# A change to a kernel

A Trainium2 kernel in raw Bass. Each change is traced through the code before it is run; then its result is given, and at the end why.

## The inputs

From the reference program:

~~~python
kernel_name = 'mk_adj_preln_d4_adj_r2_d3ea9e'
~~~

The reference program's inputs, by name, type and shape:

~~~text
x: float32 [8, 1024, 256]
adj: float32 [8, 1024, 1024]
L0_gnn_Wq_w: float32 [256, 256]
L0_gnn_Wq_b: float32 [256]
L0_gnn_Wk_w: float32 [256, 256]
L0_gnn_Wk_b: float32 [256]
L0_gnn_Wv_w: float32 [256, 256]
L0_gnn_Wv_b: float32 [256]
L1_gnn_w: float32 [256, 256]
L2_gnn_W: float32 [256, 512]
L3_gnn_Wv: float32 [256, 256]
L3_gnn_bv: float32 [256]
L3_gnn_aw: float32 [512, 1]
L3_gnn_ab: float32 [1]
L3_gnn_Wk: float32 [3, 256, 256]
L3_gnn_bk: float32 [3, 256]
~~~

## The kernel

This version passes the check below. Parts that the changes do not touch are left out, as marked.

~~~python
from contextlib import ExitStack
import concourse.bass as bass
from concourse import mybir
F32 = mybir.dt.float32
F32R = mybir.dt.float32r
ALU = mybir.AluOpType
ACT = mybir.ActivationFunctionType
P = 128
B, N, D = 8, 1024, 256
NB = N // P
FB = D // P
CH = 512
# ... lines 13 to 15 left out
RW = D + 2
ACCS = 4
S_BANK = 4
HRING = 3
# ... lines 20 to 22 left out
LNS = 4 * NB
# ... lines 24 to 28 left out
BLOCKS_PE = "O4 T0 O5 T1 J0 O6 T2 J1 T3 J2 O7 T4 J3 T5 J4 F0 T6 J5 F1 T7 J6 F2 J7 F3 F4 F5 F6 F7"
BLOCKS_ACT = "N0 H0 N1 N2 H1 R0 N3 H2 R1 N4 H3 R2 N5 H4 R3 N6 H5 R4 H6 R5 N7 H7 R6 R7"
BLOCKS_DVE = ("X0 S0 X1 S1 X2 S2 H0 X3 S3 H1 X4 S4 R0 H2 R1 X5 S5 H3 X6 S6 R2 H4 R3 X7 S7 H5 R4 H6 R5 "
              "H7 R6 R7 Q0")
WEIGHTS_PE = ("O4 T0 O5 T1 J0 O6 T2 J1 I0 T3 J2 T4 I1 O7 J3 I2 T5 I3 G0 J4 G1 T6 J5 I4 T7 J6 G2 I5 J7 "
              "G3 I6 G4 I7 G5 V0 G6 V1 V2 V3 G7 V4 V5 V6 V7")
WEIGHTS_ACT = ("N0 H0 N1 N2 H1 R0 N3 H2 R1 N4 H3 R2 N5 H4 R3 N6 C0 N7 H5 G0 R4 H6 E0 H7 G1 R5 R6 E1 W0 "
               "G2 R7 E2 C1 W1 G3 E3 G4 W2 E4 G5 W3 E5 W4 E6 G6 W5 E7 W6 G7 W7 K0 K1 K2 K3")
WEIGHTS_DVE = ("X0 S0 X1 S1 X2 S2 H0 X3 S3 H1 X4 S4 R0 H2 R1 X5 S5 H3 X6 S6 R2 H4 X7 S7 R3 L0 H5 R4 H6 "
               "L1 H7 P0 R5 R6 L2 P1 R7 W0 L3 P2 W1 L4 P3 W2 L5 P4 W3 L6 P5 W4 L7 D0 Y0 Y1 Y2 Y3 P6 W5 "
               "P7 W6 W7")
WEIGHTS_POOL = "N0 N1 N2 N3 N4 N5 N6 N7 S0 S1 S2 S3 S4 K4 K5 K6 K7 S5 S6 S7 B0 B1"
# ... lines 41 to 54 stand in the diff
        def sb(name, shape, dt=F32):
            return ctx.enter_context(nc.sbuf_tensor(name, shape, dt))
        def sem(name):
            return ctx.enter_context(nc.semaphore(name))
        KB = 1024
        base = -(-nc.sbuf_base // 32) * 32
        sb("slab", [P, 124 * KB // 4])
        def at(name, shape, dt, off):
            return nc.alloc_sbuf_tensor_at(name, shape, dt, offset=base + off)
        a_hi = at("a_hi", [P, NB, N], F32R, 0)
        a_lo = at("a_lo", [P, NB, N], F32R, 32 * KB)
        a_work = at("a_work", [P, NB, N], F32, 32 * KB)
        t_hi = at("t_hi", [P, FB, N], F32R, 64 * KB)
        t_lo = at("t_lo", [P, FB, N], F32R, 72 * KB)
        terms = at("terms", [P, 7, BPC, D], F32, 64 * KB)
        G1, OWN = 0, 5
        si8 = at("si8", [P, N], F32, 72 * KB)
        r3 = at("r3", [P, R3_RING, D + 2], F32, 80 * KB)
        p_hi = at("p_hi", [P, RING, CH], F32R, 80 * KB)
        p_lo = at("p_lo", [P, RING, CH], F32R, 86 * KB)
# ... lines 75 to 82 stand in the diff
        wk2_raw = at("wk2_raw", [P, FB, D], F32, 110 * KB)
# ... lines 84 to 90 stand in the diff
        ab_raw = at("ab_raw", [P, 1], F32, 23 * KB + 128)
        bb = at("bb", [P, 2, FB], F32, 23 * KB + 160)
        aws = at("aws", [P, FB], F32, 23 * KB + 192)
        ones = at("ones", [P, P], F32, 24 * KB)
        bk_two = at("bk_two", [P, D], F32, 123 * KB)
        x_in = sb("x_in", [P, NB, D])
        x = at("x", [P, NB, D], F32, 108 * KB)
        r_hi = [sb(f"r{k}_hi", [P, NB, RW], F32R) for k in range(2)]
        r_lo = [sb("r0_lo", [P, NB, D], F32R), at("r1_lo", [P, NB, D], F32R, 116 * KB)]
        adj_in = sb("adj_in", [P, 2, 2, CH])
        wm = [sb(f"wm_{s}", [P, FB, D], F32R) for s in ("hi", "lo")]
        wv = [sb(f"wv_{s}", [P, FB, RW], F32R) for s in ("hi", "lo")]
        w1 = [sb(f"w1_{s}", [P, FB, D], F32R) for s in ("hi", "lo")]
        w2 = [sb(f"w2_{s}", [P, FB, 2 * D], F32R) for s in ("hi", "lo")]
        wk2 = [sb(f"wk2_{s}", [P, FB, RW], F32R) for s in ("hi", "lo")]
        wk10 = [sb(f"wk10_{s}", [P, FB, 2 * D], F32R) for s in ("hi", "lo")]
        bv_row = sb("bv_row", [P, D])
# ... lines 108 to 117 left out
        minus_half = sb("minus_half", [P, 1])
        tc = sb("tc", [P, FB])
        g0 = sb("g0", [P, 1])
        s0 = sb("s0", [P, 1])
        g = sb("g", [P, NB])
        sj8 = sb("sj8", [P, NB])
        sj2 = sb("sj2", [P, NB])
        den = sb("den", [P, NB])
# ... lines 126 to 133 stand in the diff
        adj_loaded = [sem("adj_loaded0"), sem("adj_loaded1")]
        setup_v, setup_p, setup_pe = sem("setup_v"), sem("setup_p"), sem("setup_pe")
        bn_done, mv_done = sem("bn_done"), sem("mv_done")
        ve_done, rstd_done, nmr_done = sem("ve_done"), sem("rstd_done"), sem("nmr_done")
        xb_done = sem("xb_done")
        h_done, hthi_done = sem("h_done"), sem("hthi_done")
        tr_done = sem("tr_done")
        htlo_done = sem("htlo_done")
        pj_done, rhi_done, rlo_done = sem("pj_done"), sem("rhi_done"), sem("rlo_done")
        tp_done, thi_done, tlo_done = sem("tp_done"), sem("thi_done"), sem("tlo_done")
        s_done, exp_done, mul_done = sem("s_done"), sem("exp_done"), sem("mul_done")
        phi_done, plo_done, pv_done = sem("phi_done"), sem("plo_done"), sem("pv_done")
        ahi_done, alo_done = sem("ahi_done"), sem("alo_done")
        res_done, res_read = sem("res_done"), sem("res_read")
        den_done, rden_done, x2_done, out_done = sem("den_done"), sem("rden_done"), sem("x2_done"), sem("out_done")
        si_done, si_read = sem("si_done"), sem("si_read")
        leaky_done, e3_done = sem("leaky_done"), sem("e3_done")
        mul3_done, whi_done, wlo_done = sem("mul3_done"), sem("whi_done"), sem("wlo_done")
# ... lines 152 to 167 stand in the diff
                return (6, 7)[j % 2]
            return 6 if j % 2 == 0 or (l == 1 and j < BPC) else 4
        def last_use(bank, l, j):
            q = l * NB + j
            return next((p + 1 for p in range(q - 1, -1, -1) if bank(*divmod(p, NB)) == bank(l, j)), 0)
        T_BANKS = (7, 5, 7, 5)
        T_FIRST = (0, 1, 0, 1)
        SI_BANKS = (0, 1)
        GH_BANKS = (2, 3, 7, 6, 5, 4, 7, 6)
        NEXT = 4
# ... lines 178 to 181 left out
        def blk(j):
            return slice(j * P, (j + 1) * P)
# ... lines 184 to 188 left out
        def halves(w):
            return w.rearrange("(a p) n -> p a n", p=P)
        block = ctx.enter_context(nc.Block())
        @block.sync
        def _(sp):
            def load_x(i):
                sp.dma_start(x_in[:], x_d[i].rearrange("(j p) d -> p j d", p=P)).then_inc(x_loaded, 16)
            def load_adj(i, s):
                c, pair_of = s % 8 // 4, s % 4
                src = adjT_d[i].rearrange("(a m p) n -> a p m n", m=2, p=P)[pair_of][:, :, chunk(c)]
                sp.dma_start(adj_in[:, s % 2], src).then_inc(adj_loaded[s % 2], 16)
            def freed(i, s):
                if s <= 9:
                    sp.wait_ge(mul_done, i * NT + 2 * (s - 1))
                    sp.wait_ge(alo_done, i * NV + s - 1)
                else:
                    sp.wait_ge(mul3_done, i * NV + s - 9)
            def graph(i, more):
# ... lines 207 to 209 left out
                sp.wait_ge(res_read, i * RES + L1)
# ... lines 211 to 217 left out
                        freed(i, s)
                        load_adj(i + 1, s - 16)
                for j, end in ((0, 4), (4, 8)) if more else ((0, 4), (4, 6), (6, 7), (7, 8)):
                    store(i, j, end)
            def store(i, j, end):
                sp.wait_ge(out_done, i * NB + end)
                sp.dma_start(out_d[i].rearrange("(j p) d -> p j d", p=P)[:, j:end],
                             x[:, j:end]).then_inc(stored, 16)
# ... lines 226 to 233 stand in the diff
            ):
                sp.dma_start(dst, src).then_inc(w_more_loaded, 16)
            for i in range(B):
                graph(i, i + 1 < B)
            sp.wait_ge(stored, 16 * (1 + 2 * (B - 1) + 4))
        @block.gpsimd
        def _(pool):
            gp = nc.gpsimd
            gp.memset(ident[:], 0.0).then_inc(setup_p, 1)
            gp.memset(minus_half[:], -0.5).then_inc(setup_p, 1)
            pool.wait_ge(setup_p, 2)
            gp.affine_select(out=ident[:], in_=ident[:], compare_op=ALU.not_equal, fill=1.0, base=0,
                             pattern=[[-1, P]], channel_multiplier=1).then_inc(setup_p, 1)
            def rstds(i, l, j):
                q = l * NB + j + 1
                pool.wait_ge(mv_done, i * LNS + q)
                gp.tensor_scalar(ve[:, j:j + 1], mv[:, j, 1:2], LN_EPS, 1.0, ALU.add, ALU.mult).then_inc(ve_done, 1)
                pool.wait_ge(ve_done, i * LNS + q)
                gp.tensor_tensor(rstd[:, j:j + 1], ve[:, j:j + 1], minus_half[:], ALU.pow).then_inc(rstd_done, 1)
                pool.wait_ge(rstd_done, i * LNS + q)
                gp.tensor_scalar(nmr[:, j:j + 1], mv[:, j, 0:1], rstd[:, j:j + 1], -1.0,
                                 ALU.mult, ALU.mult).then_inc(nmr_done, 1)
            def own3(i, c):
                pool.wait_ge(g1_done, i * NB + (c + 1) * BPC)
                gp.tensor_tensor(terms[:, OWN + c], terms[:, OWN + c],
                                 bk_row[:].unsqueeze(1).broadcast_to([P, BPC, D]), ALU.add).then_inc(own_done, 1)
            def split_g(i, j):
                pool.wait_ge(ghi_done, i * NB + j + 1)
                gp.tensor_tensor(r_lo[0][:, j, 0:D], term(G1, j), r_hi[0][:, j, 0:D].bitcast(F32),
                                 ALU.subtract).then_inc(glo_late_done, 1)
            def rstds_first(k):
# ... lines 265 to 267 left out
                gp.tensor_scalar(ve[:, n], mv[:, n, 1], LN_EPS, 1.0, ALU.add, ALU.mult).then_inc(ve_done, count)
                gp.tensor_scalar(neg[:, n], mv[:, n, 0], -1.0, 1.0, ALU.mult, ALU.mult).then_inc(neg_done, count)
                pool.wait_ge(ve_done, k.stop)
                gp.tensor_tensor(rstd[:, n], ve[:, n], minus_half[:].broadcast_to([P, count]),
                                 ALU.pow).then_inc(rstd_done, count)
                pool.wait_ge(neg_done, k.stop)
                pool.wait_ge(rstd_done, k.stop)
                gp.tensor_tensor(nmr[:, n], neg[:, n], rstd[:, n], ALU.mult).then_inc(nmr_done, count)
            rstds_first(range(0, 2))
            rstds_first(range(2, 4))
            rstds_first(range(4, 8))
            steps = [3]
            def link(ins):
# ... lines 281 to 291 stand in the diff
                if k == 0:
                    assert steps[0] == SETUP_WV
# ... lines 294 to 305 stand in the diff
                    rstds(i, 1, j)
                for j in range(NB):
                    rstds(i, 2, j)
                for what, j in WEIGHTS_POOL.split():
                    if what == "S":
                        if i + 1 < B:
                            rstds(i, NEXT, int(j))
                    else:
                        {"N": lambda i, j: rstds(i, 3, j), "B": own3, "K": split_g}[what](i, int(j))
        @block.scalar
        def _(act):
# ... lines 317 to 326 stand in the diff
                q = l * NB + j + 1
                act.wait_ge(nmr_done, i * LNS + q)
                if q > HRING:
                    act.wait_ge(tr_done, i * LNS + q - HRING)
                src = x_in if l in (0, NEXT) else x
                sc.activation(h[:, (q - 1) % HRING], src[:, j], ACT.Relu, bias=nmr[:, j:j + 1],
                              scale=rstd[:, j:j + 1]).then_inc(h_done, 1)
            def ht(i, l, j):
                act.wait_ge(tr_done, i * LNS + l * NB + j + 1)
                sc.copy(ht_hi[:, :, blk(j)],
                        ps[:, tr_bank(l, j), 0:D].rearrange("p (a n) -> p a n", a=FB)).then_inc(hthi_done, 1)
            def right(i, l, j):
                k = l % 2
                act.wait_ge(pj_done, i * LNS + l * NB + j + 1)
                if l == 2:
                    sc.copy(term(OWN, j), ps[:, pj_bank(l, j), D:2 * D])
                if l == 3:
                    if j >= R3_RING:
                        act.wait_ge(rlo_done, i * LNS + l * NB + j - R3_RING + 1)
                        act.wait_ge(sj_done, i * NB + j - R3_RING + 1)
                        act.wait_ge(si_done, i * NB + j - R3_RING + 1)
                    sc.copy(r3[:, j % R3_RING], ps[:, pj_bank(l, j), 0:D + 2]).then_inc(r3_done, 1)
                    sc.activation(esi[:, j:j + 1], ps[:, pj_bank(l, j), D + 1:D + 2], ACT.Exp,
                                  scale=-0.2).then_inc(esi_done, 1)
                sc.copy(r_hi[k][:, j, 0:D], ps[:, pj_bank(l, j), 0:D]).then_inc(rhi_done, 1)
            def adj_hi(i, v):
                mb, n = pair(v)
                act.wait_ge(adj_loaded[v % 2], i * 128 + 16 * (v // 2 + 1))
                sc.copy(a_hi[:, mb, n], adj_in[:, v % 2]).then_inc(ahi_done, 1)
# ... lines 356 to 362 stand in the diff
                              bias=tc[:, db:db + 1]).then_inc(thi_done, 1)
            def weighed(i, t):
                c, m = divmod(t, NB)
                if m == NB - 1:
                    act.wait_ge(res_done, i * RES + (c + 1) * BPC)
                else:
                    act.wait_ge(pv_done, i * (NT - 2) + t - c + 1)
            def expo(i, t):
                m = t % NB
                if t < NB:
                    act.wait_ge(rlo_done, i * LNS + t + 1)
# ... lines 374 to 376 left out
                sc.activation(p_work[:, t % RING], ps[:, S_BANK + t % 2], ACT.Exp,
# ... lines 378 to 381 left out
            def si_copy(i, c):
                act.wait_ge(si_done, i * NB + (c + 1) * BPC)
                sc.mul(si8[:, chunk(c)], ps[:, SI_BANKS[c]], 0.8).then_inc(si_read, 1)
# ... lines 385 to 395 left out
            def g1_copy(i, k):
                act.wait_ge(gh_done, i * NB + k + 1)
                sc.copy(terms[:, k // BPC:k // BPC + OWN + 1:OWN, k % BPC],
                        ps[:, GH_BANKS[k]].rearrange("p (a n) -> p a n", a=2)).then_inc(g1_done, 1)
            def g_split(i, j):
                act.wait_ge(res_read, i * RES + L3A + j + 1)
                sc.copy(r_hi[0][:, j, 0:D], term(G1, j)).then_inc(ghi_done, 1)
            AFTER = {9: [(norm, 0)], 10: [(norm, 1), (norm, 2)], 11: [(ht, 0)],
                     12: [(ht, 1), (right, 0), (norm, 3)], 13: [(ht, 2), (right, 1)],
                     14: [(ht, 3), (right, 2)], 15: [(right, 3)]}
            steps = {"N": norm, "H": ht, "R": right, "C": lambda i, l, c: si_copy(i, c),
                     "E": lambda i, l, v: exp3(i, v),
                     "W": lambda i, l, v: w_split(i, v), "G": lambda i, l, k: g1_copy(i, k),
# ... lines 409 to 418 stand in the diff
                    if t + 1 < NT:
                        expo(i, t + 1)
                    if t == 0:
                        right(i, 0, 2)
                    p_split(i, t)
                    if t % 2 == 1 and t + 1 < NT:
                        adj_hi(i, (t + 1) // 2)
                    if t < 5:
                        right(i, 0, t + 3)
                    for what, j in AFTER.get(t, ()):
                        what(i, 1, j)
                for l, order in ((1, TAIL_ACT), (2, BLOCKS_ACT), (3, WEIGHTS_ACT)):
                    for what, j in order.split():
                        steps[what](i, l, int(j))
                for what, j in LAST_ACT.split():
                    if what == "K" or i + 1 < B:
                        steps[what](i, NEXT, int(j))
        @block.vector
        def _(dve):
            ve_ = nc.vector
            steps = [0]
            def link(ins):
                steps[0] += 1
                ins.then_inc(setup_v, 1)
                dve.wait_ge(setup_v, steps[0])
            def split(w, dst, src):
                link(ve_.tensor_copy(dst(w[0]), src))
                link(ve_.tensor_tensor(dst(w[1]), src, dst(w[0]).bitcast(F32), ALU.subtract))
            for k in range(2):
                ve_.memset(r_hi[k][:, :, D:D + 1].bitcast(F32), 1.0)
                link(ve_.memset(r_hi[k][:, :, D + 1:RW].bitcast(F32), 0.0))
            for w in wv:
                link(ve_.memset(w[:, :, D:RW].bitcast(F32), 0.0))
            link(ve_.memset(ones[:], 1.0))
            def stats(i, l, j):
# ... lines 454 to 456 left out
                elif l == NEXT:
                    if j == 0:
                        dve.wait_ge(x_loaded, i * 16 + 16)
                elif l == 3:
# ... lines 461 to 463 left out
                src = x_in if l in (0, NEXT) else x
                ve_.bn_stats(bn[:, j], src[:, j]).then_inc(bn_done, 1)
                dve.wait_ge(bn_done, i * LNS + q)
                ve_.bn_aggr(mv[:, j], bn[:, j]).then_inc(mv_done, 1)
            def ht(i, l, j):
                dve.wait_ge(hthi_done, i * LNS + l * NB + j + 1)
                ve_.tensor_tensor(ht_lo[:, :, blk(j)], ps[:, tr_bank(l, j), 0:D].rearrange("p (a n) -> p a n", a=FB),
                                  ht_hi[:, :, blk(j)].bitcast(F32), ALU.subtract).then_inc(htlo_done, 1)
            def right(i, l, j):
                k = l % 2
                dve.wait_ge(rhi_done, i * LNS + l * NB + j + 1)
                last = ps[:, pj_bank(l, j), D:D + 1]
                if l == 0:
                    ve_.tensor_scalar(g[:, j:j + 1], last, g0[:], None, ALU.add)
                ve_.tensor_tensor(r_lo[k][:, j, 0:D], ps[:, pj_bank(l, j), 0:D],
                                  r_hi[k][:, j, 0:D].bitcast(F32), ALU.subtract).then_inc(rlo_done, 1)
            def right3(i, j):
                dve.wait_ge(r3_done, i * NB + j + 1)
                last = r3[:, j % R3_RING, D:D + 1]
                ve_.tensor_scalar(sj8[:, j:j + 1], last, s0[:], 0.8, ALU.add, ALU.mult)
                ve_.tensor_scalar(sj2[:, j:j + 1], last, s0[:], 0.2, ALU.add, ALU.mult).then_inc(sj_done, 1)
                dve.wait_ge(rhi_done, i * LNS + 3 * NB + j + 1)
                ve_.tensor_tensor(r_lo[1][:, j, 0:D], r3[:, j % R3_RING, 0:D], r_hi[1][:, j, 0:D].bitcast(F32),
                                  ALU.subtract).then_inc(rlo_done, 1)
            def res0(i, j):
                dve.wait_ge(res_done, i * RES + L0 + j + 1)
                if j in ENDS:
                    k, n = slice(j, ENDS[j]), list(ENDS).index(j)
                    dve.wait_ge(res_done, i * RES + L0 + k.stop)
                    ve_.reciprocal(rden[:, k], ps[:, bank_of(k), D]).then_inc(rden_done, 1)
# ... lines 494 to 497 left out
                dve.wait_ge(xb_done, i * NB + j + 1)
                ve_.scalar_tensor_tensor(out=x[:, j], in0=ps[:, j % ACCS, 0:D], scalar=rden[:, j:j + 1],
                                         in1=x_in[:, j], op0=ALU.mult, op1=ALU.add).then_inc(res_read, 1)
            def res1(i, j):
                dve.wait_ge(res_done, i * RES + L1 + j + 1)
                ve_.tensor_scalar(den[:, j:j + 1], ps[:, j % ACCS, D:D + 1], DEG_EPS, None,
                                  ALU.max).then_inc(den_done, 1)
                ve_.tensor_tensor(x[:, j], ps[:, j % ACCS, 0:D], x[:, j], ALU.add).then_inc(res_read, 1)
            def divide2(i, _):
                dve.wait_ge(den_done, i * DEN + NB)
                ve_.reciprocal(rden[:], den[:]).then_inc(rden_done, 1)
            def res2(i, j):
# ... lines 510 to 512 left out
                ve_.scalar_tensor_tensor(out=u[:, j % 2], in0=ps[:, j % ACCS, 0:D], scalar=rden[:, j:j + 1],
                                         in1=term(OWN, j), op0=ALU.mult, op1=ALU.add).then_inc(res_read, 1)
                dve.wait_ge(res_read, i * RES + L2 + j + 1)
                ve_.scalar_tensor_tensor(out=x[:, j], in0=u[:, j % 2], scalar=0.0, in1=x[:, j],
                                         op0=ALU.max, op1=ALU.add).then_inc(x2_done, 1)
            def divide(i, j):
                k, n = slice(j, ENDS[j]), list(ENDS).index(j)
                dve.wait_ge(res_done, i * RES + L3A + k.stop)
                dve.wait_ge(esi_done, i * NB + k.stop)
                ve_.scalar_tensor_tensor(out=den[:, k], in0=esi[:, k], scalar=SUM_EPS, in1=ps[:, bank_of(k), D],
                                         op0=ALU.mult, op1=ALU.add).then_inc(den_done, 1)
# ... lines 524 to 526 left out
            def res3a(i, j):
                ve_.scalar_tensor_tensor(out=term(G1, j), in0=ps[:, j % ACCS, 0:D], scalar=rden[:, j:j + 1],
                                         in1=term(G1, j), op0=ALU.mult, op1=ALU.add).then_inc(res_read, 1)
# ... lines 530 to 533 left out
            def res3b(i, j):
                dve.wait_ge(res_done, i * RES + L3B + j + 1)
                dve.wait_ge(own_done, i * 2 + j // BPC + 1)
                ve_.scalar_tensor_tensor(out=u[:, j % 2], in0=ps[:, j % ACCS, 0:D], scalar=rden[:, j:j + 1],
                                         in1=term(OWN, j), op0=ALU.mult, op1=ALU.add).then_inc(res_read, 1)
                dve.wait_ge(res_read, i * RES + L3B + j + 1)
                ve_.scalar_tensor_tensor(out=x[:, j], in0=u[:, j % 2], scalar=0.0, in1=x[:, j],
                                         op0=ALU.max, op1=ALU.add).then_inc(out_done, 1)
            def adj_loads(i, s):
                dve.wait_ge(adj_loaded[s % 2], i * 128 + 16 * (s // 2 + 1))
            def product(i, t):
# ... lines 545 to 549 left out
                ve_.tensor_tensor(p_work[:, t % RING], p_work[:, t % RING], adj, ALU.mult).then_inc(mul_done, 1)
# ... lines 551 to 561 left out
            def product3(i, v):
# ... lines 563 to 565 left out
                ve_.tensor_tensor(a_work[:, mb, n], a_work[:, mb, n], adj_in[:, v % 2],
                                  ALU.mult).then_inc(mul3_done, 1)
            def leaky(i, v):
# ... lines 569 to 571 left out
                for m in range(mb.start, mb.stop):
                    ve_.tensor_scalar(a_work[:, m, n], si8[:, n], sj8[:, m:m + 1], 0.0,
                                      ALU.add, ALU.max).then_inc(leaky_done, 1)
# ... lines 575 to 578 left out
                                  ALU.subtract).then_inc(wlo_done, 1)
            AFTER = {8: [(stats, 0)], 9: [(stats, 1), (stats, 2)], 10: [(stats, 3)], 11: [(ht, 0)],
                     12: [(ht, 1), (right, 0)], 13: [(ht, 2), (right, 1)], 14: [(ht, 3), (right, 2)],
                     15: [(right, 3)]}
            def t_split(i, l, v):
                db, c = v % 2, v // 2
                dve.wait_ge(thi_done, i * 4 + l + v + 1)
                bank = (T_FIRST if (i, l) == (0, 0) else T_BANKS)[v]
# ... lines 587 to 616 stand in the diff
                right(i, 0, 1)
                product(i, 0)
                right(i, 0, 2)
                for t in range(NT):
                    if t + 1 < NT:
                        product(i, t + 1)
                    p_split(i, t)
                    if t < 5:
                        right(i, 0, t + 3)
# ... lines 626 to 630 left out
                    for what, j in AFTER.get(t, ()):
                        what(i, 1, j)
                for l, res, order in ((1, res0, TAIL_DVE), (2, res1, BLOCKS_DVE), (3, res2, WEIGHTS_DVE)):
                    steps = {"X": res, "S": lambda i, j: stats(i, l, j), "H": lambda i, j: ht(i, l, j),
                             "R": right3 if l == 3 else lambda i, j: right(i, l, j), "L": leaky, "P": product3, "W": w_split, "Q": divide2, "D": divide, "Y": res3a}
                    for what, j in order.split():
                        steps[what](i, int(j))
                for what, j in LAST_DVE.split():
                    if what in "SHt" and i + 1 == B:
                        continue
                    {"K": split_g, "D": divide, "Y": res3a, "X": res3b, "S": lambda i, j: stats(i, NEXT, j),
                     "H": lambda i, j: ht(i, NEXT, j), "t": lambda i, v: t_split(i, NEXT, v)}[what](i, int(j))
        @block.tensor
        def _(pe):
            mm = nc.tensor.matmul
# ... lines 646 to 667 stand in the diff
                mm(out[:, 0:b_lo.shape[-1]], a_hi_, b_lo, start=False, stop=False)
                return mm(out, a_lo_, b_hi, start=False, stop=last)
            def tr(i, l, j):
                q = l * NB + j
                if (i, q) == (0, 0):
                    pe.wait_ge(setup_p, 3)
                pe.wait_ge(h_done, i * LNS + q + 1)
                if last_use(tr_bank, l, j):
                    pe.wait_ge(htlo_done, i * LNS + last_use(tr_bank, l, j))
                for fb in range(FB):
                    last = nc.tensor.transpose(ps[:, tr_bank(l, j), blk(fb)], h[:, q % HRING, blk(fb)], ident[:])
                last.then_inc(tr_done, 1)
            def pj(i, l, j):
                q = l * NB + j
# ... lines 682 to 691 stand in the diff
                elif last_use(pj_bank, l, j):
                    pe.wait_ge(rlo_done, i * LNS + last_use(pj_bank, l, j))
                if l == 1 and j == 0:
                    pe.wait_ge(setup_v, SETUP_V)
                    pe.wait_ge(setup_p, SETUP_P)
                for fb in range(FB):
                    last = three(ps[:, pj_bank(l, j), 0:width], ht_hi[:, fb, blk(j)], ht_lo[:, fb, blk(j)],
                                 w[0][:, fb], w[1][:, fb], fb == 0, fb == FB - 1)
                last.then_inc(pj_done, 1)
            def agg(i, a, m, j, wait=None):
# ... lines 702 to 706 left out
                last = three(ps[:, j % ACCS, 0:width], a_hi[:, m, blk(j)], a_lo[:, m, blk(j)],
                             r_hi[k][:, m, 0:width], r_lo[k][:, m, 0:D], m == 0, m == NB - 1)
                if m == NB - 1:
                    last.then_inc(res_done, 1)
            def group(i, a, m):
                if a == L3B:
                    pe.wait_ge(glo_late_done, i * BPC + m - BPC + 1)
                else:
                    pe.wait_ge(rlo_done, i * LNS + a + m + 1)
# ... lines 716 to 720 left out
            def score(i, t):
# ... lines 722 to 726 left out
                for db in range(FB):
                    last = three(ps[:, S_BANK + t % 2], t_hi[:, db, blk(m)], t_lo[:, db, blk(m)],
                                 ht_hi[:, db, chunk(c)], ht_lo[:, db, chunk(c)], db == 0, db == FB - 1)
                last.then_inc(s_done, 1)
            def weigh(i, t):
                c, m = divmod(t, NB)
                pe.wait_ge(plo_done, i * NT + t + 1)
                if t < NB:
                    pe.wait_ge(rlo_done, i * LNS + t + 1)
                for j in range(BPC):
# ... lines 737 to 742 stand in the diff
                        last.then_inc(res_done, 1)
                    elif j == BPC - 1:
                        last.then_inc(pv_done, 1)
            def run(i, l, a, order):
                f = {L0: L1, L1: L2, L3B: L3B}.get(a)
                for what, j in order.split():
                    j = int(j)
                    if l == NEXT and i + 1 == B and what in "Tt":
                        continue
                    if what == "T":
                        tr(i, l, j)
                    elif what == "J":
                        pj(i, l, j)
                    elif what == "O":
                        single(i, a, j)
                    elif what == "F":
                        group(i, f, j)
                    elif what == "I":
                        si_row(i, j)
                    elif what == "G":
                        gh(i, j)
                    elif what == "t":
                        t_product(i, l, j)
                    elif what == "V":
# ... lines 767 to 769 left out
            def early(i, a, j):
                if j == 0:
                    if a == L3B:
                        pe.wait_ge(glo_done, i * BPC + BPC)
                    else:
                        pe.wait_ge(rlo_done, i * LNS + a + BPC)
# ... lines 776 to 778 left out
            def t_product(i, l, v):
                db, c = v % 2, v // 2
                if (i, l, v) == (0, 0, 0):
                    pe.wait_ge(setup_v, SETUP_M)
                pe.wait_ge(htlo_done, i * LNS + l * NB + (BPC * (c + 1) if l == 0 else NB))
                if v >= 2:
                    pe.wait_ge(tlo_done, i * 4 + l + v - 1)
                bank = (T_FIRST if (i, l) == (0, 0) else T_BANKS)[v]
                for fb in range(FB):
                    last = three(ps[:, bank], wm[0][:, fb, blk(db)], wm[1][:, fb, blk(db)],
                                 ht_hi[:, fb, chunk(c)], ht_lo[:, fb, chunk(c)], fb == 0, fb == FB - 1)
                last.then_inc(tp_done, 1)
            def si_row(i, j):
# ... lines 792 to 795 left out
                nc.tensor.transpose(ps[:, SI_BANKS[c], blk(j % BPC)],
                                    r3[:, j % R3_RING, D + 1:D + 2].broadcast_to([P, P]),
                                    ident[:]).then_inc(si_done, 1)
            def gh(i, k):
                if k < 2:
                    pe.wait_ge(res_read, i * RES + L2 + BPC + GH_BANKS[k] + 1)
                elif k in (2, 4):
                    pe.wait_ge(htlo_done, i * LNS + LNS + k // 2 - 2)
                elif k in (3, 5):
                    pe.wait_ge(rhi_done, i * LNS + LNS + k // 2 - 2)
                else:
                    pe.wait_ge(g1_done, i * NB + k - 3)
                for fb in range(FB):
                    last = three(ps[:, GH_BANKS[k]], ht_hi[:, fb, blk(k)], ht_lo[:, fb, blk(k)],
                                 wk10[0][:, fb], wk10[1][:, fb], fb == 0, fb == FB - 1)
                last.then_inc(gh_done, 1)
            def weighed(i, v):
# ... lines 813 to 816 left out
                pe.wait_ge(rlo_done, i * LNS + 3 * NB + min(2 * v + 2, NB))
                pe.wait_ge(wlo_done, i * NV + v + 1)
                for m in range(2 * v % NB, 2 * v % NB + 2):
                    for j in range(c * BPC, (c + 1) * BPC):
                        agg(i, L3A, m, j)
            AFTER = {10: [(tr, 0)], 11: [(tr, 1), (pj, 0)], 12: [(tr, 2), (pj, 1)],
                     13: [(tr, 3), (pj, 2)], 14: [(pj, 3)]}
            for what, j in FIRST_PE.split():
                j = int(j)
                if what == "M":
                    m_product(j)
                elif what == "T":
# ... lines 829 to 841 stand in the diff
                pj(i, 0, 3)
                for t in range(NT):
                    if t + 2 < NT:
                        score(i, t + 2)
                    if t < 4:
                        pj(i, 0, t + 4)
                    weigh(i, t)
                    for what, j in AFTER.get(t, ()):
                        what(i, 1, j)
# ... lines 851 to 856 left out
def kernel(x, adj, L0_gnn_Wq_w, L0_gnn_Wq_b, L0_gnn_Wk_w, L0_gnn_Wk_b, L0_gnn_Wv_w, L0_gnn_Wv_b,
           L1_gnn_w, L2_gnn_W, L3_gnn_Wv, L3_gnn_bv, L3_gnn_aw, L3_gnn_ab, L3_gnn_Wk, L3_gnn_bk):
    import numpy as np
    import concourse.bacc as bacc
    from concourse.bass_utils import run_bass_kernel_spmd
    def col(v):
        return np.asarray(v).reshape(-1, P).T
    def row(v):
        return np.asarray(v).reshape(1, -1)
    Wk, W2 = np.asarray(L3_gnn_Wk), np.asarray(L2_gnn_W)
# ... lines 867 to 874 stand in the diff
        "wv3T": np.asarray(L3_gnn_Wv).T, "bv3": col(L3_gnn_bv),
        "aw": np.asarray(L3_gnn_aw).reshape(2, FB, P).transpose(2, 0, 1), "ab": row(L3_gnn_ab),
        "wk2": Wk[2], "wk10": np.concatenate([Wk[1], Wk[0]], axis=1),
        "bk3": L3_gnn_bk,
    }
    nc = bacc.Bacc("TRN2", target_bir_lowering=False, num_devices=1)
    arrays = {f"{n}_dram": np.ascontiguousarray(a) for n, a in arrays.items()}
    args = [nc.dram_tensor(n, a.shape, mybir.dt.from_np(a.dtype), kind="ExternalInput").ap()
            for n, a in arrays.items()]
    out = nc.dram_tensor("out_dram", (B, N, D), F32, kind="ExternalOutput").ap()
    gnn_program(nc, *args, out)
    r = run_bass_kernel_spmd(nc, [arrays], core_ids=[0])
    return r.results[0]["out_dram"]
~~~

## The check

Each version is built for the chip and then run in the instruction-level simulator with its race detector on. The run must end, and the outputs must be finite and agree with the reference within bounds. A version can fail by a data race, a semaphore race, a deadlock, NaN or inf, wrong values, a read of memory that it has not written, or a refusal by the build. The simulator fills memory that was never written with NaN and refuses most reads of bytes that still belong to an earlier tile. The race detector takes semaphore waits and drains, with what follows from them, as order. Queue order serves between TensorE's matmuls and transposes, except in the row-tile case below; on another engine it does not order a compute instruction's write after an earlier compute instruction's read, whatever the distance. It also counts as data races, when nothing orders them, two engines on one PSUM bank and 32-partition quadrant, reads included; two matmuls from different row tiles of one tiling mode into one bank and quadrant; and two Pool instructions in which different Q7 cores both read or both write the same 16 partitions, the cores being counted from each operand's start partition. A wait on an engine's compute instruction covers its earlier compute instructions. Most reads of SBUF or PSUM bytes last written under another tensor's name are refused, padding included.

## Change 1, to the kernel above

~~~diff
--- before.py
+++ after.py
@@ -41,14 +41,14 @@
 TAIL_PE = "E0 E1 T4 E2 T5 E3 J4 T6 J5 T7 F4 J6 F5 J7 F6 F7"
 TAIL_ACT = "N4 N5 H4 N6 H5 N7 R4 H6 R5 H7 R6 R7"
 TAIL_DVE = "X4 S4 X5 X6 S5 X7 S6 S7 H4 H5 R4 H6 R5 H7 R6 R7"
-FIRST_PE = "M0 M1 T0 T1 a0 T2 b0 T3 c0 T4 a1 T5 b1 t0 t1 T6 c1 T7 o0 t2 t3"
-FIRST_ACT = "N0 N1 N2 H0 H1 N3 H2 N4 H3 N5 H4 N6 H5 N7 t0 H6 t1 H7 t2 t3"
-FIRST_DVE = "S0 S1 S2 S3 S4 S5 S6 S7 B0 H0 H1 M0 H2 M1 H3 H4 H5 C0 t0 H6 t1 H7 V0 t2 t3"
+FIRST_PE = "M0 T0 T1 M1 T2 T3 b0 b1 t0 T4 T5 t1 J0 T6 T7 o0 J1 t2 t3 c0 c1"
+FIRST_ACT = "N0 N1 N2 H0 H1 N3 H2 H3 N4 N5 N6 H4 t0 H5 N7 H6 t1 H7 R0 t2 R1 t3"
+FIRST_DVE = "S0 S1 S2 S3 S4 S5 S6 S7 H0 H1 M0 M1 H2 H3 C0 H4 H5 t0 H6 t1 H7 B0 G0 t2 t3 V0"
 LAST_PE = "T0 T1 E0 E1 E2 T2 E3 T3 F4 T4 F5 T5 F6 T6 F7 T7 O4 t0 t1 O5 t2 O6 t3 O7"
 LAST_ACT = "N0 N1 N2 H0 H1 K4 K5 K6 K7 N3 H2 N4 H3 N5 H4 N6 H5 N7 H6 H7 t0 t1 t2 t3"
 LAST_DVE = ("S0 S1 S2 K0 K1 K2 K3 S3 S4 D4 Y4 D5 Y5 H0 Y6 Y7 H1 S5 H2 S6 H3 S7 H4 H5 H6 X0 H7 X1 X2 "
             "X3 X4 t0 t1 X5 t2 X6 t3 X7")
-def gnn_program(nc, x_d, adjT_d, Wq_d, Wk_d, bq_d, bk_d, WvT_d, bv_d, w1_d, w2_d,
+def gnn_program(nc, x_d, adjT_d, Wq_d, Wk_d, bk_d, WvT_d, bv_d, w1_d, w2_d,
                 wv3T_d, bv3_d, aw_d, ab_d, wk2_d, wk10_d, bk3_d, out_d):
     ctx = ExitStack()
     with ctx:
@@ -75,8 +75,8 @@
         p_work = at("p_work", [P, RING, CH], F32, 86 * KB)
         ht_hi = at("ht_hi", [P, FB, N], F32R, 92 * KB)
         ht_lo = at("ht_lo", [P, FB, N], F32R, 100 * KB)
-        wq_raw = at("wq_raw", [P, FB, D], F32, 0)
-        wk_raw = at("wk_raw", [P, FB, D], F32, 2 * KB)
+        wq_raw = at("wq_raw", [P, FB, D + 1], F32, 0)
+        wk_raw = at("wk_raw", [P, FB, D], F32, 4 * KB)
         wv_raw = at("wv_raw", [P, FB, D], F32, 32 * KB)
         w1_raw = at("w1_raw", [P, FB, D], F32, 108 * KB)
         wv3_raw = at("wv3_raw", [P, FB, D], F32, 8 * KB)
@@ -84,7 +84,7 @@
         w2_raw = at("w2_raw", [P, FB, 2 * D], F32, 112 * KB)
         wk10_raw = at("wk10_raw", [P, FB, 2 * D], F32, 116 * KB)
         bk3_raw = at("bk3_raw", [P, 3, D], F32, 120 * KB)
-        bq_raw = at("bq_raw", [P, FB], F32, 23 * KB)
+        bq_raw = wq_raw[:, :, D]
         bk_raw = at("bk_raw", [P, FB], F32, 23 * KB + 32)
         bv3_raw = at("bv3_raw", [P, FB], F32, 23 * KB + 64)
         aw_raw = at("aw_raw", [P, 2, FB], F32, 23 * KB + 96)
@@ -126,8 +126,9 @@
         esi = sb("esi", [P, NB])
         rden = sb("rden", [P, NB])
         ps = ctx.enter_context(nc.psum_tensor("ps", [P, 8, CH], F32))
-        qk_loaded, w_loaded, wv_loaded, bv_loaded, w_more_loaded = (
-            sem("qk_loaded"), sem("w_loaded"), sem("wv_loaded"), sem("bv_loaded"), sem("w_more_loaded"))
+        qk_loaded, bk_loaded, wv_loaded, aw_loaded, bv_loaded, w_more_loaded = (
+            sem("qk_loaded"), sem("bk_loaded"), sem("wv_loaded"), sem("aw_loaded"), sem("bv_loaded"),
+            sem("w_more_loaded"))
         x_first = [sem(f"x_first{k}") for k in range(4)]
         neg_done = sem("neg_done")
         x_loaded, stored = sem("x_loaded"), sem("stored")
@@ -152,16 +153,19 @@
         r3_done, sj_done, esi_done = sem("r3_done"), sem("sj_done"), sem("esi_done")
         gh_done, g1_done, own_done = sem("gh_done"), sem("g1_done"), sem("own_done")
         ghi_done, glo_done, glo_late_done = sem("ghi_done"), sem("glo_done"), sem("glo_late_done")
-        SETUP_BB = 2 + 2 + 1 + 3
-        SETUP_M = SETUP_BB + 2 * FB
-        SETUP_T = SETUP_M + 1 + 2
-        SETUP_V = SETUP_T + 2 + 2
+        SETUP_M = 2 + 2 + 1 + 2 * FB + 2
+        SETUP_TC = SETUP_M + 1
+        SETUP_BB = SETUP_TC + 3
+        SETUP_G = SETUP_BB + 1
+        SETUP_V = SETUP_G + 2 + 1
         SETUP_WV = 3 + 2
         SETUP_P = SETUP_WV + 2 * 4 + 2
         WEIGHTS = ((wv, wv_raw), (w1, w1_raw), (w2, w2_raw), (wk2, wk2_raw), (wk10, wk10_raw))
         R_OF = {L0: 0, L1: 1, L2: 0, L3A: 1, L3B: 0}
-        N_QK, N_W, N_W_MORE = 2, 6, 5
+        N_QK, N_AW, N_W_MORE = 2, 4, 5
         def tr_bank(l, j):
+            if l == 0:
+                return (5, 4)[j % 2]
             return 7 if j % 2 == 0 or (l == 1 and j < BPC) else 5
         def pj_bank(l, j):
             if l == 0:
@@ -226,8 +230,11 @@
             for k in range(4):
                 sp.dma_start(x_in[:, 2 * k:2 * k + 2],
                              x_d[0].rearrange("(j p) d -> p j d", p=P)[:, 2 * k:2 * k + 2]).then_inc(x_first[k], 16)
+            sp.dma_start(bk_raw[:], bk_d).then_inc(bk_loaded, 16)
             for s in range(2):
                 load_adj(0, s)
+            for dst, src in ((bv3_raw[:], bv3_d), (aw_raw[:], aw_d), (ab_raw[:], ab_d.partition_broadcast(P))):
+                sp.dma_start(dst, src).then_inc(aw_loaded, 16)
             for dst, src in (
                 (w1_raw[:], halves(w1_d)), (w2_raw[:], halves(w2_d)), (wk2_raw[:], halves(wk2_d)),
                 (wk10_raw[:], halves(wk10_d)), (bk3_raw[:], bk3_d.partition_broadcast(P)),
@@ -281,11 +288,17 @@
                 steps[0] += 1
                 ins.then_inc(setup_p, 1)
                 pool.wait_ge(setup_p, steps[0])
+            def add_bv(i, j):
+                pool.wait_ge(h_done, i * LNS + j + 1)
+                gp.tensor_tensor(x_in[:, j], x_in[:, j], bv_row[:], ALU.add).then_inc(xb_done, 1)
             for k, ((hi, lo), raw) in enumerate(WEIGHTS):
                 width = raw.shape[2]
                 if k == 0:
                     pool.wait_ge(wv_loaded, 16)
                 elif k == 1:
+                    pool.wait_ge(bv_loaded, 16)
+                    for j in range(NB):
+                        add_bv(0, j)
                     pool.wait_ge(w_more_loaded, 16 * N_W_MORE)
                 link(gp.tensor_copy(hi[:, :, 0:width], raw[:]))
                 link(gp.tensor_tensor(lo[:, :, 0:width], raw[:], hi[:, :, 0:width].bitcast(F32), ALU.subtract))
@@ -294,12 +307,11 @@
             link(gp.tensor_tensor(bk_two[:], bk3_raw[:, 0], bk3_raw[:, 1], ALU.add))
             link(gp.tensor_tensor(bk_row[:], bk_two[:], bk3_raw[:, 2], ALU.add))
             assert steps[0] == SETUP_P
-            pool.wait_ge(bv_loaded, 16)
             for i in range(B):
                 for v in range(NV):
                     for j in range(2 * v, min(2 * v + 2, NB)):
-                        pool.wait_ge(h_done, i * LNS + j + 1)
-                        gp.tensor_tensor(x_in[:, j], x_in[:, j], bv_row[:], ALU.add).then_inc(xb_done, 1)
+                        if i > 0:
+                            add_bv(i, j)
                     for j in {4: (0, 1, 2), 5: (3,)}.get(v, ()):
                         rstds(i, 1, j)
                 for j in range(BPC, NB):
@@ -317,10 +329,8 @@
             sc = nc.scalar
             for dst, src, loaded in (
                 (wk_raw[:], halves(Wk_d), qk_loaded), (wq_raw[:], halves(Wq_d), qk_loaded),
-                (wv_raw[:], halves(WvT_d), wv_loaded), (bq_raw[:], bq_d, w_loaded), (bk_raw[:], bk_d, w_loaded),
-                (wv3_raw[:], halves(wv3T_d), w_loaded), (bv3_raw[:], bv3_d, w_loaded), (aw_raw[:], aw_d, w_loaded),
-                (ab_raw[:], ab_d.partition_broadcast(P), w_loaded),
-                (bv_row[:], bv_d.partition_broadcast(P), bv_loaded),
+                (wv_raw[:], halves(WvT_d), wv_loaded),
+                (bv_row[:], bv_d.partition_broadcast(P), bv_loaded), (wv3_raw[:], halves(wv3T_d), aw_loaded),
             ):
                 act.dma_start(dst, src).then_inc(loaded, 16)
             def norm(i, l, j):
@@ -356,7 +366,7 @@
             def t_split(i, l, v):
                 db, c = v % 2, v // 2
                 if (i, l, v) == (0, 0, 0):
-                    act.wait_ge(setup_v, SETUP_T)
+                    act.wait_ge(setup_v, SETUP_TC)
                 act.wait_ge(tp_done, i * 4 + l + v + 1)
                 bank = (T_FIRST if (i, l) == (0, 0) else T_BANKS)[v]
                 sc.activation(t_hi[:, db, chunk(c)], ps[:, bank], ACT.Identity,
@@ -409,10 +419,10 @@
                      "K": lambda i, l, j: g_split(i, j), "t": t_split}
             for what, j in FIRST_ACT.split():
                 steps[what](0, 0, int(j))
-            act.wait_ge(setup_v, SETUP_V)
             for i in range(B):
-                right(i, 0, 0)
-                right(i, 0, 1)
+                if i > 0:
+                    right(i, 0, 0)
+                    right(i, 0, 1)
                 expo(i, 0)
                 adj_hi(i, 0)
                 for t in range(NT):
@@ -587,30 +597,35 @@
                 ve_.scalar_tensor_tensor(out=t_lo[:, db, chunk(c)], in0=ps[:, bank],
                                          scalar=tc[:, db:db + 1], in1=t_hi[:, db, chunk(c)].bitcast(F32),
                                          op0=ALU.add, op1=ALU.subtract).then_inc(tlo_done, 1)
+            def m_split(i, l, fb):
+                dve.wait_ge(setup_pe, 1)
+                split(wm, lambda w: w[:, fb], ps[:, fb, 0:D])
+                if fb == FB - 1:
+                    split(wv, lambda w: w[:, :, D:D + 1], ps[:, 0:2, D:D + 1])
+                    assert steps[0] == SETUP_M
+            def columns(i, l, _):
+                dve.wait_ge(setup_pe, 2)
+                link(ve_.tensor_copy(tc[:], ps[:, 2:4, 0]))
+                assert steps[0] == SETUP_TC
             def biases(i, l, _):
-                dve.wait_ge(w_loaded, 16 * N_W)
-                link(ve_.tensor_tensor(bb[:, 0], bq_raw[:], bk_raw[:], ALU.mult))
+                dve.wait_ge(bk_loaded, 16)
+                dve.wait_ge(aw_loaded, 16 * N_AW)
+                link(ve_.tensor_tensor(bb[:, 0], bq_raw, bk_raw[:], ALU.mult))
                 link(ve_.tensor_tensor(aws[:], aw_raw[:, 0], aw_raw[:, 1], ALU.add))
                 link(ve_.tensor_tensor(bb[:, 1], bv3_raw[:], aws[:], ALU.mult))
                 assert steps[0] == SETUP_BB
-            def m_split(i, l, fb):
-                dve.wait_ge(setup_pe, 1)
-                split(wm, lambda w: w[:, fb], ps[:, fb, 0:D])
-            def columns(i, l, _):
-                assert steps[0] == SETUP_M
-                dve.wait_ge(setup_pe, 2)
-                link(ve_.tensor_copy(tc[:], ps[:, 2:4, 1]))
-                split(wv, lambda w: w[:, :, D:D + 1], ps[:, 2:4, 0:1])
-                assert steps[0] == SETUP_T
+            def g_bias(i, l, _):
+                dve.wait_ge(setup_pe, 3)
+                link(ve_.tensor_copy(g0[:], ps[:, 2, 8:9]))
+                assert steps[0] == SETUP_G
             def more_columns(i, l, _):
+                dve.wait_ge(setup_pe, 4)
                 split(wk2, lambda w: w[:, :, D:D + 2], ps[:, 2:4, 2:4])
-                dve.wait_ge(setup_pe, 3)
-                link(ve_.tensor_copy(g0[:], ps[:, 4, 0:1]))
-                link(ve_.tensor_tensor(s0[:], ps[:, 4, 1:2], ab_raw[:], ALU.add))
+                link(ve_.tensor_tensor(s0[:], ps[:, 2, 9:10], ab_raw[:], ALU.add))
                 assert steps[0] == SETUP_V
             for what, j in FIRST_DVE.split():
                 {"S": stats, "H": ht, "t": t_split, "B": biases, "M": m_split, "C": columns,
-                 "V": more_columns}[what](0, 0, int(j))
+                 "G": g_bias, "V": more_columns}[what](0, 0, int(j))
             ve_.memset(u[:, 0, 0:1], 0.0).then_inc(stored, 16)
             for i in range(B):
                 right(i, 0, 0)
@@ -646,22 +661,24 @@
             def m_product(fb):
                 pe.wait_ge(qk_loaded, 16 * N_QK)
                 for ob in range(FB):
-                    last = mm(ps[:, fb, 0:D], wk_raw[:, ob, blk(fb)], wq_raw[:, ob], start=ob == 0, stop=ob == 1)
+                    last = mm(ps[:, fb, 0:D + 1], wk_raw[:, ob, blk(fb)], wq_raw[:, ob], start=ob == 0, stop=ob == 1)
                 if fb == FB - 1:
                     last.then_inc(setup_pe, 1)
             def column(k, fb):
-                w, vec, col = ((wk_raw, bq_raw[:].unsqueeze(1), 0), (wq_raw, bk_raw[:].unsqueeze(1), 1),
-                               (wv3_raw, aw_raw[:], 2))[k]
-                pe.wait_ge(w_loaded, 16 * N_W)
+                w, vec, col = ((wq_raw, bk_raw[:].unsqueeze(1), 0), (wv3_raw, aw_raw[:], 2))[k]
+                if k == 0:
+                    pe.wait_ge(bk_loaded, 16)
+                else:
+                    pe.wait_ge(aw_loaded, 16 * N_AW)
                 for ob in range(FB):
                     last = mm(ps[:, 2 + fb, col:col + vec.shape[1]], w[:, ob, blk(fb)], vec[:, :, ob],
                               start=ob == 0 and col == 0, stop=ob == 1, skip_group_check=True)
-                if (k, fb) == (2, FB - 1):
+                if fb == FB - 1:
                     last.then_inc(setup_pe, 1)
             def bias_sums():
                 pe.wait_ge(setup_v, SETUP_BB)
                 for ob in range(FB):
-                    last = mm(ps[:, 4, 0:2], ones[:], bb[:, :, ob], start=ob == 0, stop=ob == 1)
+                    last = mm(ps[:, 2, 8:10], ones[:], bb[:, :, ob], start=False, stop=ob == 1, skip_group_check=True)
                 last.then_inc(setup_pe, 1)
             def three(out, a_hi_, a_lo_, b_hi, b_lo, first, last):
                 mm(out, a_hi_, b_hi, start=first, stop=False)
@@ -682,10 +699,9 @@
                 w = (wv, w1, w2, wk2)[l]
                 width = w[0].shape[2]
                 pe.wait_ge(htlo_done, i * LNS + q + 1)
-                if (l, j) == (0, 1):
+                if (l, j) == (0, 1) and i > 0:
                     pe.wait_ge(tlo_done, i * 4 + 3)
                 if (i, l, j) == (0, 0, 0):
-                    pe.wait_ge(setup_v, SETUP_T)
                     pe.wait_ge(setup_p, SETUP_WV)
                 if l == 3 and j >= 2:
                     pe.wait_ge(rhi_done, i * LNS + last_use(pj_bank, l, j))
@@ -737,6 +753,8 @@
                     n = c * BPC + j
                     if m == 0 and n >= ACCS:
                         pe.wait_ge(res_read, i * RES + n - ACCS + 1)
+                    elif (i, t, j) == (0, 0, 0):
+                        pe.wait_ge(setup_v, SETUP_V)
                     last = three(ps[:, j, 0:RW], p_hi[:, t % RING, blk(j)], p_lo[:, t % RING, blk(j)],
                                  r_hi[0][:, m], r_lo[0][:, m, 0:D], m == 0, m == NB - 1)
                     if m == NB - 1:
@@ -829,13 +847,16 @@
                     tr(0, 0, j)
                 elif what == "t":
                     t_product(0, 0, j)
+                elif what == "J":
+                    pj(0, 0, j)
                 elif what == "o":
                     bias_sums()
                 else:
-                    column("abc".index(what), j)
+                    column("bc".index(what), j)
             for i in range(B):
-                pj(i, 0, 0)
-                pj(i, 0, 1)
+                if i > 0:
+                    pj(i, 0, 0)
+                    pj(i, 0, 1)
                 score(i, 0)
                 score(i, 1)
                 pj(i, 0, 2)
@@ -867,8 +888,8 @@
     arrays = {
         "x": x,
         "adjT": np.asarray(adj).transpose(0, 2, 1),
-        "wq": L0_gnn_Wq_w, "wk": L0_gnn_Wk_w,
-        "bq": col(L0_gnn_Wq_b), "bk": col(L0_gnn_Wk_b),
+        "wq": np.concatenate([np.asarray(L0_gnn_Wq_w), np.asarray(L0_gnn_Wq_b).reshape(-1, 1)], axis=1),
+        "wk": L0_gnn_Wk_w, "bk": col(L0_gnn_Wk_b),
         "wvT": np.asarray(L0_gnn_Wv_w).T, "bv": row(L0_gnn_Wv_b),
         "w1": L1_gnn_w,
         "w2": np.concatenate([W2[:, D:].T, W2[:, :D].T], axis=1),
~~~

### Trace

1. The diff, hunk by hunk.
 - Order strings FIRST_PE, FIRST_ACT and FIRST_DVE change. Step `a` goes; `J0 J1` move into FIRST_PE, `R0 R1` into FIRST_ACT, and `G0` is new on DVE.
 - `bq_d` is dropped. `wq_raw` becomes [P, FB, D+1] at 0, `wk_raw` moves to 4 KB, and `bq_raw = wq_raw[:, :, D]`.
 - Semaphores: `w_loaded` is replaced by `bk_loaded` and `aw_loaded`.
 - Constants SETUP_M, TC, BB, G, V and N_AW=4; `tr_bank` for l=0 gives banks 5/4.
 - SP gains the loads of bk, bv3, aw and ab; ACT keeps five loads.
 - Pool: `add_bv` for i=0 moves between the wv split and the other weight splits.
 - ACT: `t_split` waits SETUP_TC; the wait on SETUP_V goes; right 0 and 1 run in the loop only for i>0.
 - DVE: `m_split` also splits the wv column from banks 0:2 column D; `columns`, `biases`, `g_bias` and `more_columns` are rearranged.
 - PE: M is D+1 wide, columns b and c go to banks 2/3, bias sums to bank 2 columns 8:10; waits change in `pj` and `weigh`.
 - Host: wq has bq appended.

2. Do the `setup_v` counts agree? Memsets give 2+2+1=5. M0 and M1 add 4, and the wv split adds 2, giving 11 = SETUP_M. C0 gives 12 = SETUP_TC, B0 gives 15 = SETUP_BB, G0 gives 16 = SETUP_G, V0 gives 19 = SETUP_V. All asserts hold.

3. Does `setup_pe` agree? In PE order, M1 gives 1, b1 gives 2, o0 gives 3, c1 gives 4. DVE waits 1, 2, 3 and 4 in M, C, G and V. It matches.

4. Load counts: `aw_loaded` gets three SP DMAs and the wv3 DMA, 64 = 16*N_AW. `qk_loaded` gets 32. `bk_loaded` gets 16. Each wait asks for the full total.

5. Space: `wq_raw` takes 2*257*4 = 2056 bytes, ending below 4096. `wk_raw` spans 4096 to 6144, and `wv3_raw` starts at 8192. No overlap.

6. Can `adj_hi(0, 0)` overwrite wq/wk in `a_hi` now that ACT no longer waits SETUP_V? ACT runs `expo(0, 0)` first, with `act.wait_ge(rlo_done, i * LNS + t + 1)`, i.e. 1. DVE's `right(0,0,0)`, which raises it, follows V0, which waited `setup_pe` 4. Every PE and DVE reader of the raw tensors is therefore finished.

7. Values: M column D is the sum of wk.T times bq, the old column a. Column b lands at column 0, read as `ps[:, 2:4, 0]`. Sums land at 8 and 9, read as `8:9` and `9:10`. b0 and b1 carry start, clearing the bits of banks 2 and 3. By the Trainium skill's PSUM page, a matmul without the first flag overwrites where the bit is clear and adds where set. Columns 2:4 and 8:10 are thus right with start=False.

8. Does t0 overwrite bank 0 before M is read? `pe.wait_ge(setup_v, SETUP_M)` comes first, and M1's reads of banks 0:2 are counted in it. J0 follows t0, so wv's extra column is ready, and `setup_p` SETUP_WV covers Pool's part.

9. Deadlock? T2 and T3 need htlo 1 and 2, which DVE's H0 H1 give before M0. M0 waits for M1, ahead of T2 on PE. C0 waits for b1, ahead of t0. T4 needs htlo 3 from H2 after M1. ACT t0 needs 12, then thi 1 frees DVE t0. o0 needs 15 from B0, which follows t1 and H7; both need only PE work before o0. G0 follows o0. t2 needs htlo 8 and tlo 1. R1 needs J1, already issued. The chain runs.

10. Transposes: the l=0 readers use the same `tr_bank`. For i>0, `tr(i,1,0)` in bank 7 now has last_use 0, though NEXT used bank 7. Earlier on PE, `pj(i,0,7)` at t=3 waited htlo i*32+8, so those reads are finished. For score in bank 4, t2's htlo 8 covers the first transposes' reads.

11. `add_bv(0, j)` writes `x_in` after `h_done` j+1, so the norm read and the statistics behind it are done; `bv_loaded` is waited before. `xb_done` still rises once per j.

12. Bank 2 now has several users: b0, C0's read, o0, G0's read, c0, V0's read. C0 against o0: o0 waits setup_v 15, above C0's 12; ordered. V0 against weigh: the new `pe.wait_ge(setup_v, SETUP_V)` orders it.

13. G0 against c0: is there an order? G0 is `dve.wait_ge(setup_pe, 3)` and then `tensor_copy(g0[:], ps[:, 2, 8:9])`, raising setup_v to 16. PE after o0 runs J1, t2, t3, c0.
 - J1 waits htlo 2. The tlo wait is only for i>0, and the setup_p wait only for j=0. Its last_use is 0.
 - t2 waits htlo 8 and tlo 1; t3 waits htlo 8 and tlo 2. DVE order is `t0 H6 t1 H7 B0 G0`, so tlo 2 and htlo 8 both precede G0.
 - c0 has only `pe.wait_ge(aw_loaded, 16 * N_AW)`, raised by DMAs that wait for nothing on DVE.
 PE's highest setup_v wait at that point is 15, below G0's 16. SETUP_G is used only in the assert and the arithmetic.

14. Hence c0's write to `ps[:, 2, 2:4]` and DVE's read of `ps[:, 2, 8:9]` have no order. The columns differ, but bank and quadrants are the same. The Trainium skill's PSUM page says two engines on one bank and quadrant collide even at disjoint columns, and asks for semaphore guards by bank. The matmuls of J1, t2 and t3 only make time pass. c0 is also not held by the loop's SETUP_V wait, which comes later.

15. Weighing: counts, space, values and progress close. The unordered pair in bank 2, G0's read and c0's write, is open on every schedule as far as waits go. The numbers would probably still be right, since different columns are touched, so the first failure expected is the race report.

Verdict before the run: it fails with a data race (chance of passing: 6 in 100).

### Result

The version failed with a data race.

~~~text
PsumBankConflict: PSUM bank conflict (core 0): PE WRITE(ps) and the earlier DVE READ(ps) both use PSUM bank 2, partitions 0-31, and nothing orders them: the earlier instruction is DVE instruction #44 and engine PE is only synchronized with DVE instructions through #43.
Prior Instruction I-6047 : DVE TensorCopy wait:S[setup_pe]>=3 out=[dt.float32@g0_set:[[1, 128], [1, 1]]] in=[dt.float32@ps_set+1032:[[4096, 128], [1, 1]]]  update:S[setup_v]++1
Current Instruction I-11044 :  PE Matmult wait:S[aw_loaded]>=64 out=[dt.float32@ps_set+1026:[[4096, 128], [1, 2]]] in=[dt.float32@aw_raw_73_set:[[4, 128], [2, 2]], dt.float32@wv3_raw_66_set:[[512, 128], [1, 128]]] start_tensor_calc=False stop_tensor_calc=False tile_size=(128, 128) tile_position=(0, 0) 
~~~

## Trying a fix

Step 13 found this fault: DVE instruction #44 is G0's read at `ps+1032`, bank 2 column 8, while the matmul at `ps+1026` is c0, ordered only through #43. c0 needs SETUP_G. A second lost order is likely: `add_bv(0, j)` no longer follows the splits, so `xb_done` stops protecting `w1_raw`, `w2_raw` from `res0`'s writes to `x`.

~~~diff
--- before.py
+++ after.py
@@ -506,4 +506,6 @@
                     dve.wait_ge(stored, i * 32 + 16)
                     dve.wait_ge(setup_p, SETUP_P)
+                if i == 0:
+                    dve.wait_ge(setup_p, SETUP_P)
                 dve.wait_ge(xb_done, i * NB + j + 1)
                 ve_.scalar_tensor_tensor(out=x[:, j], in0=ps[:, j % ACCS, 0:D], scalar=rden[:, j:j + 1],
@@ -671,4 +673,5 @@
                 else:
                     pe.wait_ge(aw_loaded, 16 * N_AW)
+                    pe.wait_ge(setup_v, SETUP_G)
                 for ob in range(FB):
                     last = mm(ps[:, 2 + fb, col:col + vec.shape[1]], w[:, ob, blk(fb)], vec[:, :, ob],
~~~

G0 raises `setup_v` to 16 after o0, t2's and t3's needed counts, so c0 can wait for it without a cycle; V0 follows c1. The Pool splits need only loads and eight `h_done` counts, all earlier than `res0`, so 15 of `setup_p` arrives. Both waits add order and change no count. The remaining risk is another lost order behind left-out lines. Chance of passing: 85 in 100.

The patched version passed the check.

The run confirms that the patched version passes in the simulator; it was not run on a chip. The wait on `SETUP_G` cures the race and keeps the layout, giving up only the freedom of c0 and c1 to run beside `G0`: `B0` was already finished by then, since `o0` stands before c0 on TensorE and waits for `SETUP_BB`. The wait in `res0` rests on a guess about left-out lines, and the patch's own context weakens it. `res0` already had `dve.wait_ge(setup_p, SETUP_P)` just above, under a condition that is not printed; the wait on `stored` beside it asks 16 for the first graph, which the `memset` of `u` supplies. So the second lost order is unlikely, and the added wait probably repeats one that was there. No run tested it alone or showed the second fault.

## Why change 1 failed

The rule is the PSUM page's in the Trainium skill: two engines on one bank and quadrant at once collide, disjoint columns included, so the guard goes by bank and quadrant, not by address. Before the change the sums lay in bank 4 and every column matmul preceded `bias_sums`, so none could follow the read of `g0`. A chip has the same unordered pair; whether the accesses meet in time was not run.

The trace in hindsight. Steps 13 and 14 decided it. Step 9's "M0 waits for M1, ahead of T2 on PE" holds: FIRST_PE places M1 ahead of T2, and M1 raises the `setup_pe` 1 that M0 waits for. Its "T4 needs htlo 3 from H2 after M1" holds too: with banks (5, 4), T4 reuses T2's bank, last_use is 3, and FIRST_DVE places H2 after M1. Step 10's reading of the NEXT transposes rests on the `htlo_done` wait in `pj` and holds. Step 11 follows `add_bv` only for `x_in`; it does not ask what orders the Pool splits' reads of the raw weights before the writes of `x`. The older wait on `SETUP_P` in `res0` does so wherever its unprinted condition holds. Step 15's "The numbers would probably still be right" was not run, and its reason, "since different columns are touched", does not hold on a chip, where a colliding read can return wrong data at disjoint columns too.

To carry over. When results share a PSUM bank and instructions move around another engine's accesses, check that each pair of accesses by two engines to one bank and quadrant, reads included, is ordered by waits, directly or through a chain, whatever the columns.
